# Per-pair slot ranking moved from a vector-engine scan to accumulating PE matmuls over a widened PSUM rank tile

A Trainium2 kernel in raw Bass, reviewed for correctness before it was run.

## The reference

~~~python
import numpy as np
import jax
import jax.numpy as jnp
def _softmax(x, axis=-1):
    return jax.nn.softmax(x, axis=axis)
def _gelu(x):
    return jax.nn.gelu(x, approximate=True)
def _silu(x):
    return jax.nn.silu(x)
def _sigmoid(x):
    return jax.nn.sigmoid(x)
def _layernorm(x, axis=-1, eps=1e-05):
    m = jnp.mean(x, axis=axis, keepdims=True)
    v = jnp.var(x, axis=axis, keepdims=True)
    return (x - m) / jnp.sqrt(v + eps)
def _scatter_add(tgt, idx, src, axis=0):
    return tgt.at[idx].add(src)
def _segment_sum(src, seg, n):
    return jax.ops.segment_sum(src, seg, n)
kernel_name = 'mk_gnn_preln_d1_gnn_r32_bc9a25'
def setup_inputs(seed: int=0):
    np.random.seed(seed)
    _w = jnp.asarray
    def _rec_inputs():
        import jax
        import jax.numpy as jnp
        _gk = jax.random.key(seed)
        x = -0.0005121 + 1.001 * jax.random.normal(jax.random.fold_in(_gk, 1), (3125, 64), jnp.float32)
        _s = jax.random.randint(jax.random.fold_in(_gk, 2), (25000,), 0, 3125, jnp.int32)
        _d = jax.random.randint(jax.random.fold_in(_gk, 3), (25000,), 0, 3125, jnp.int32)
        _loop = jnp.arange(3125, dtype=jnp.int32)
        src = jnp.concatenate([_s, _d, _loop])
        dst = jnp.concatenate([_d, _s, _loop])
        _o = jnp.argsort(dst, stable=True)
        src = src[_o]
        dst = dst[_o]
        edge_attr_64 = 0.000189758 + 1.00013 * jax.random.normal(jax.random.fold_in(_gk, 12), (53125, 64), jnp.float32)
        return (x, src, dst, edge_attr_64)
    x, src, dst, edge_attr_64 = _rec_inputs()
    def _L0_gnn_setup():
        import jax, jax.numpy as jnp
        import numpy as np
        N_NODES = 50000
        N_EDGES = 25000
        IN_NODE = 64
        IN_EDGE = 64
        HIDDEN = 128
        OUT_NODE = 64
        def _linear_params(key, fan_in, fan_out):
            k1, k2 = jax.random.split(key)
            bound = 1.0 / np.sqrt(fan_in)
            W = jax.random.uniform(k1, (fan_out, fan_in), jnp.float32, -bound, bound)
            b = jax.random.uniform(k2, (fan_out,), jnp.float32, -bound, bound)
            return (W, b)
        key = jax.random.key(seed)
        ks = jax.random.split(key, 10)
        src_node_features = jax.random.normal(ks[0], (N_NODES, IN_NODE), jnp.float32)
        edge_index = jax.random.randint(ks[1], (2, N_EDGES), 0, N_NODES, dtype=jnp.int32).astype(jnp.int64)
        edge_attr = jax.random.normal(ks[2], (N_EDGES, IN_EDGE), jnp.float32)
        u = jax.random.normal(ks[3], (1, 16), jnp.float32)
        batch = jnp.zeros((N_NODES,), jnp.int64)
        W1a, b1a = _linear_params(ks[4], IN_NODE + IN_EDGE, HIDDEN)
        W1b, b1b = _linear_params(ks[5], HIDDEN, OUT_NODE)
        W2a, b2a = _linear_params(ks[6], IN_NODE + OUT_NODE, HIDDEN)
        W2b, b2b = _linear_params(ks[7], HIDDEN, OUT_NODE)
        Wr, br = _linear_params(ks[8], OUT_NODE + IN_NODE, OUT_NODE)
        return {'src_node_features': src_node_features, 'edge_index': edge_index, 'edge_attr': edge_attr, 'u': u, 'batch': batch, 'W1a': W1a, 'b1a': b1a, 'W1b': W1b, 'b1b': b1b, 'W2a': W2a, 'b2a': b2a, 'W2b': W2b, 'b2b': b2b, 'Wr': Wr, 'br': br}
    _L0_gnn_all = _L0_gnn_setup()
    _L0_gnn_in = {k: v for k, v in _L0_gnn_all.items() if k in ('u', 'W1a', 'b1a', 'W1b', 'b1b', 'W2a', 'b2a', 'W2b', 'b2b', 'Wr', 'br')}
    del _L0_gnn_all
    return {'x': x, 'src': src, 'dst': dst, 'edge_attr_64': edge_attr_64, 'L0_gnn_u': _L0_gnn_in['u'], 'L0_gnn_W1a': _L0_gnn_in['W1a'], 'L0_gnn_b1a': _L0_gnn_in['b1a'], 'L0_gnn_W1b': _L0_gnn_in['W1b'], 'L0_gnn_b1b': _L0_gnn_in['b1b'], 'L0_gnn_W2a': _L0_gnn_in['W2a'], 'L0_gnn_b2a': _L0_gnn_in['b2a'], 'L0_gnn_W2b': _L0_gnn_in['W2b'], 'L0_gnn_b2b': _L0_gnn_in['b2b'], 'L0_gnn_Wr': _L0_gnn_in['Wr'], 'L0_gnn_br': _L0_gnn_in['br']}
def reference(x, src, dst, edge_attr_64, L0_gnn_u, L0_gnn_W1a, L0_gnn_b1a, L0_gnn_W1b, L0_gnn_b1b, L0_gnn_W2a, L0_gnn_b2a, L0_gnn_W2b, L0_gnn_b2b, L0_gnn_Wr, L0_gnn_br):
    import jax
    import jax.numpy as jnp
    def _L0_gnn_ref(src_node_features, edge_index, edge_attr, u, batch, W1a, b1a, W1b, b1b, W2a, b2a, W2b, b2b, Wr, br):
        import jax, jax.numpy as jnp
        import numpy as np
        N_NODES = 50000
        N_EDGES = 25000
        IN_NODE = 64
        IN_EDGE = 64
        HIDDEN = 128
        OUT_NODE = 64
        def _linear_params(key, fan_in, fan_out):
            k1, k2 = jax.random.split(key)
            bound = 1.0 / np.sqrt(fan_in)
            W = jax.random.uniform(k1, (fan_out, fan_in), jnp.float32, -bound, bound)
            b = jax.random.uniform(k2, (fan_out,), jnp.float32, -bound, bound)
            return (W, b)
        n_nodes = src_node_features.shape[0]
        row, col = (edge_index[0], edge_index[1])
        msg = jnp.concatenate([src_node_features[col], edge_attr], axis=1)
        h = jax.nn.relu(msg @ W1a.T + b1a)
        h = h @ W1b.T + b1b
        sums = jax.ops.segment_sum(h, row, num_segments=n_nodes)
        counts = jax.ops.segment_sum(jnp.ones((h.shape[0],), h.dtype), row, num_segments=n_nodes)
        agg = sums / jnp.maximum(counts, 1.0)[:, None]
        z = jnp.concatenate([src_node_features, agg], axis=1)
        z = jax.nn.relu(z @ W2a.T + b2a)
        z = z @ W2b.T + b2b
        out = jnp.concatenate([z, src_node_features], axis=1) @ Wr.T + br
        return out
    edge_index = jnp.stack([src, dst])
    batch0 = jnp.zeros((3125,), jnp.int32)
    h = jnp.maximum(_layernorm(x, axis=-1), 0.0)
    x = x + _L0_gnn_ref(h, edge_index, edge_attr_64, L0_gnn_u, batch0, L0_gnn_W1a, L0_gnn_b1a, L0_gnn_W1b, L0_gnn_b1b, L0_gnn_W2a, L0_gnn_b2a, L0_gnn_W2b, L0_gnn_b2b, L0_gnn_Wr, L0_gnn_br)
    return x
_drawn_inputs = setup_inputs
def setup_inputs(seed=0):
    import zlib
    import numpy as np
    out = dict(_drawn_inputs(seed))
    spreads = {}
    factors = {'edge_attr_64': 8.0,
     'L0_gnn_W1a': 8.0,
     'L0_gnn_b1a': 31.231,
     'L0_gnn_W1b': 8.0,
     'L0_gnn_b1b': 60.644,
     'L0_gnn_b2a': 28.118,
     'L0_gnn_b2b': 11.325,
     'L0_gnn_br': 4.42}
    for name, (base, spread) in spreads.items():
        noise = np.random.default_rng([zlib.crc32(name.encode()), seed]).standard_normal(out[name].shape)
        drawn = base * np.exp(spread * noise) if base else spread * noise
        out[name] = jnp.asarray(drawn.astype(out[name].dtype))
    for name, factor in factors.items():
        out[name] = (out[name] * factor).astype(out[name].dtype)
    return out
~~~

## The kernel before

This version passed the check below.

Parts that the change does not touch are left out, as marked.

~~~python
import math
from contextlib import ExitStack
import concourse.bass as bass
from concourse import mybir
def gnn_layer(nc, x_chunks, x, src_cols, dst, dst_blocks, dst_cols, edges_T, w_early, w_late, out):
    f32, i32, bf16 = mybir.dt.float32, mybir.dt.int32, mybir.dt.bfloat16
    ALU, ACT, AX = mybir.AluOpType, mybir.ActivationFunctionType, mybir.AxisListType
    N, D = x.shape
    HID = 128
    EP = edges_T.shape[1]
    GE, BE, K = 1024, 512, 8
    NG, NBK, NP = EP // GE, EP // BE, EP // GE // 2
    E_REAL = 53125
    NB, BN = 25, 125
    NQ, PK = NB + 1, 2 * K
    WS, HB = 64, 256
    NW, KW = EP // HB, GE // HB
    LEAD = 26
    STEP, CARRY = N * HB // E_REAL, 17
    assert (STEP * CARRY + 1) * E_REAL == N * HB * CARRY
    def window(i, c):
        j = 2 * KW * i + c
        return STEP * j + j // CARRY - LEAD
    PAD_L, PAD_R = 32, 40
    assert window(0, 0) >= -PAD_L and window(NP - 1, KW - 1) + 2 * WS <= N + PAD_R
    MAGIC = 1.5 * 2 ** 23
    BIG = float(2 ** 18)
    EPS = 1e-5
    PAIRS = [8, 8, 6, 3, 1]
    NPH = len(PAIRS)
    STARTS = [sum(PAIRS[:ph]) for ph in range(NPH + 1)]
    assert STARTS[-1] == NP
    FIRST_GROUP = [2 * STARTS[ph] for ph in range(NPH + 1)]
# ... lines 34 to 36 left out
    C = [math.ceil((expected(ph) + 4 * math.sqrt(expected(ph))) / 128) for ph in range(NPH)]
    ROOM = [32 * math.ceil((C[ph] * 128 - expected(ph) + 4.5 * math.sqrt(expected(ph))) / 32) for ph in range(NPH)]
    LEAST = [C[ph] * 128 - ROOM[ph] for ph in range(NPH)]
    assert all(0 < ROOM[ph] <= min(256, C[ph] * 128) for ph in range(NPH))
    BEGIN = [sum(C[:ph]) * NB * 128 for ph in range(NPH)]
    SLOTS = sum(C) * NB * 128
    RW, SW = HID + 16, HID + 1
    MARK = HID
    X_PARTS = [(0, 2), (2, 9), (9, NB)]
    HALVES = [(0, 112), (112, BN)]
    CLEAR_PIECES = [(0, 7), (7, 13), (13, 19), (19, NB)]
    PAIRS_BEFORE_CLEAR = 2
    EB, DB, WB, PB = 3, 4, 2, 4
    TPR = 12
    RR = 4
    Z_BUCKETS, H_BUCKETS = 4, 4
# ... lines 53 to 64 left out
    ROUNDS_FROM, STEADY_UNTIL, A_GROUP, A_LATE_GROUP = 7, 44, 12, 24
    AFTER_PHASE = 4
# ... lines 67 to 86 left out
    def last_touch(r):
        kind, ph, b0, m = rounds[r]
        return max([q for q in range(r) if rounds[q][0] == "sum" and rounds[q][2] < b0 + m and b0 < rounds[q][2] + rounds[q][3]],
                   default=None)
    with ExitStack() as ctx:
        def sb(name, shape, dt=f32):
            return ctx.enter_context(nc.sbuf_tensor(name, shape, dt))
        def sem(name):
            return ctx.enter_context(nc.semaphore(name))
        ident = sb("ident", [128, 128])
        below = sb("below", [128, 128], bf16)
        not_below = sb("not_below", [128, 128], bf16)
        ones_row = sb("ones_row", [1, 128])
        place = sb("place", [128, 1])
        rec_mark = sb("rec_mark", [128, 1])
        marks = sb("marks", [128, BN])
        bucket_row = sb("bucket_row", [128, NQ])
        restart = sb("restart", [128, NQ, PK])
        base = sb("base", [1, NPH, NQ])
        zeros = sb("zeros", [128, 2 * RW])
        warm = sb("warm", [1, 1])
        we_in = sb("we_in", [128, HID])
        wl = sb("wl", [128, 643])
        wc = sb("wc", [HID, HID])
        w2r = sb("w2r", [HID, D])
        z_bias = sb("z_bias", [HID, 1])
        v_row = sb("v_row", [1, HID])
        w1b, w2a_r, w2a_h, w2b = (wl[0:D, k * 128:(k + 1) * 128] for k in range(4))
        wrz, br, wrh_bias = wl[0:D, 512:512 + D], wl[D:D + 1, 512:512 + D], wl[0:D + 1, 576:576 + D]
        b2b_last = wl[0:D, 642 - D:643]
# ... lines 117 to 126 left out
        starts = sb("starts", [128, 13 * CARRY])
        lane = sb("lane", [128, NP, KW])
        cols_in = sb("cols_in", [NBK, 2, HB], i32)
        block_no = sb("block_no", [NBK, 2])
        col_stat = sb("col_stat", [NBK, 6, 2])
        bad = sb("bad", [1, 16])
        flag = sb("flag", [1, 1], i32)
        src_in = sb("src_in", [128, NG, K], i32)
        srcq = sb("srcq", [128, NG, K])
        srci = sb("srci", [128, NG, K])
        mark = sb("mark", [128, NG, K])
        limit = sb("limit", [128, NG, K])
        eq = sb("eq", [128, NQ, PK])
        incl = sb("incl", [128, NQ, PK])
        slot_t = sb("slot_t", [128, NQ, PK])
        rowcnt = sb("rowcnt", [128, NQ], bf16)
        pos = sb("pos", [128, 3, PK])
        beyond = sb("beyond", [128, PB, K])
        pos_i = sb("pos_i", [128, PB, K], i32)
        region_fill = sb("region_fill", [1, NQ])
        dstb = sb("dstb", [128, DB // 2, GE], i32)
        eo = sb("eo", [128, EB, GE])
        pw = sb("pw", [128, WB, KW, HID])
        pay = sb("pay", [128, PB, K, RW])
        rows = sb("rows", [128, RR, TPR, RW])
        oh2 = sb("oh2", [128, 2, TPR, BN])
        sums = sb("sums", [BN, NB, SW])
        tot = sb("tot", [BN, 2, 3, SW])
# ... lines 155 to 160 left out
        slots_dram = nc.dram_tensor("slots_dram", (SLOTS + 128 * PB * K, RW), f32, kind="Internal").ap()
        proj_dram = nc.dram_tensor("proj_dram", (N, HID), f32, kind="Internal").ap()
        flat_rows = rows[:].rearrange("p r t w -> p (r t w)")
        node_row = flat_rows[:, 0:NB * BN]
        s_row = flat_rows[:, NB * BN:NB * BN + SW]
        pg = flat_rows[:, 3400:3400 + HID]
        s_ea = flat_rows[:, 3600:3600 + HID]
        s_miss = flat_rows[0:1, 3800:3800 + 3 * BN]
        s_onehot = pay[:].rearrange("p u k w -> p (u k w)")[:, 0:NB * BN].rearrange("p (b i) -> p b i", b=NB)
        dst_at = sb("dst_at", [128, 1], i32)
        dst_all = sb("dst_all", [128, NG * K], i32)
        bank = ctx.enter_context(nc.psum_tensor("bank", [128, 8, 512], f32))
        RANK = bank[:, 6, 0:NQ]
        names = dict(
            beyond="overflow_rows_numbered", hp="hT_margins_zeroed", sz="sums_zeroed", zero="zeros_made", pad="row_ends_set", id="identity_made", const="constants_made", v="vector_step",
            xc="x_centered", sq="squares", var="variance_made", sd="deviation", rx="relu_of_centered", h="h_made",
            hTt="h_transposed", hTe="hT_evacuated",
            lane="lanes_made", ones="ones_row_set", pw="window_projected", pc="window_copied",
            wm="weights_combined", we="combined_evacuated",
            oh="onehot_made", H="hidden_made", rl="hidden_relu", pos="slots_ready",
            rc="row_counts", rk="ranks_made", rs="ranks_read", rkd="ranks_moved_on", rkf="ranks_checked",
            bc="windows_checked", bt="check_transposed", ct="counts_transposed", bd="least_count",
            oh2="sum_onehot_made", ag="round_summed", tk="round_taken",
            xh="h_part_made", xhe="h_part_added", zh="z_h_made", zhe="z_h_evacuated",
            sb="mean_made", sT="mean_transposed", sTe="mean_T_evacuated", z="z_made", za="z_added", zr="z_relu",
            o="out_made", oe="out_added", out="out_stored", flag="flag_set")
        S = {k: sem(v) for k, v in names.items()}
# ... lines 188 to 197 left out
        L = {k: sem("slow_" + k) for k in ("dst", "ea", "pg", "H", "r", "hot", "use", "acc", "sums", "stage", "iota", "gate", "p", "pe", "pj",
# ... lines 199 to 213 left out
        ONES_EARLY = X_PARTS[0][1] * BN
# ... lines 215 to 222 left out
        NJ = len(tails)
        OUT_AT = [3, 6, NJ]
        block = ctx.enter_context(nc.Block())
        @block.sync
        def _(sp):
# ... lines 228 to 243 left out
            def load_edge_weights(u):
                sp.dma_start(pw[rest_half(u), u, :, :], w_early[WS + 1:WS + 1 + D, :].unsqueeze(1).to_broadcast((D, KW, HID))).then_inc(s_we[u], 16)
            def clear(ph, piece):
                n = ROOM[ph] // 2
                b0, b1 = CLEAR_PIECES[piece]
                per = slots_dram[BEGIN[ph]:BEGIN[ph] + NB * C[ph] * 128, :].rearrange("(b s) w -> b s w", b=NB)
                sp.dma_start(per[b0:b1, LEAST[ph]:, :].rearrange("b (p t) w -> p b (t w)", t=2),
                             zeros[0:n, :].unsqueeze(1).to_broadcast((n, b1 - b0, 2 * RW))).then_inc(s_fill[ph], 16)
            load_dst(0)
            load_edges(0)
# ... lines 254 to 259 left out
            sp.dma_start(hT[D:D + 1, ONES_EARLY:N].rearrange("o (a p) -> o a p", p=BN),
                         ones_row[:, 0:BN].unsqueeze(1).to_broadcast((1, (N - ONES_EARLY) // BN, BN))).then_inc(s_ones, 16)
            load_dst(2)
            load_edges(2)
# ... lines 264 to 316 left out
        def _(pool):
            G = nc.gpsimd
            def count(t, pattern, first, down):
                return G.iota(t, pattern=pattern, base=first, channel_multiplier=down, allow_small_or_imprecise_dtypes=True)
            G.memset(ident[:], 0.0).then_inc(S["id"], 1)
            count(place[:], [[0, 1]], 0, 1).then_inc(S["ones"], 1)
            count(starts[:].rearrange("p (a b) -> p a b", b=CARRY), [[HB, 13], [STEP, CARRY]], -LEAD, 0).then_inc(S["lane"], 1)
            pool.wait_ge(S["id"], 1)
            G.affine_select(out=ident[:], in_=ident[:], compare_op=ALU.not_equal, fill=1.0, base=0,
                            pattern=[[-1, 128]], channel_multiplier=1).then_inc(S["id"], 1)
            pool.wait_ge(S["id"], 2)
            G.memset(ones_row[:], 1.0).then_inc(S["ones"], 1)
            G.memset(hT[D:D + 1, 0:ONES_EARLY], 1.0).then_inc(S["ones"], 1)
            pool.wait_ge(S["ones"], 3)
            count(bucket_row[:], [[1, NQ]], 0, 0).then_inc(S["const"], 1)
            G.memset(restart[:], 1.0).then_inc(S["id"], 1)
            pool.wait_ge(S["id"], 3)
            G.memset(restart[:, :, 0:1], 0.0).then_inc(S["const"], 1)
            G.memset(below[:], 1.0)
            G.memset(not_below[:], 1.0)
            for ph in range(NPH):
                count(base[:, ph, 0:NB], [[C[ph] * 128, NB]], BEGIN[ph] - 1, 0)
            G.memset(base[:, :, NB:NQ], BIG).then_inc(S["id"], 1)
            pool.wait_ge(S["id"], 4)
            G.affine_select(out=below[:], in_=below[:], compare_op=ALU.is_gt, fill=0.0, base=0,
                            pattern=[[1, 128]], channel_multiplier=-1)
            G.affine_select(out=not_below[:], in_=not_below[:], compare_op=ALU.is_ge, fill=0.0, base=0,
                            pattern=[[-1, 128]], channel_multiplier=1).then_inc(S["const"], 1)
            count(beyond[:], [[128 * K, PB], [128, K]], SLOTS, 1).then_inc(S["beyond"], 1)
            count(block_no[:], [[1, 2]], 0, 2)
            count(rec_mark[:], [[0, 1]], 1, 1)
            count(marks[:], [[1, BN]], 1, 0).then_inc(S["const"], 1)
            pool.wait_ge(S["pad"], 1)
            for g in range(NG):
                u = g % PB
                if g == 2 * PAIRS_BEFORE_CLEAR:
                    pool.wait_ge(s_fill[0], 16 * len(CLEAR_PIECES))
                if g and g % 2 == 0 and g // 2 in STARTS:
                    pool.wait_ge(s_fill[STARTS.index(g // 2)], 16 * len(CLEAR_PIECES))
                pool.wait_ge(S["pos"], g + 1)
                pool.wait_ge(S["rl"], g + 1)
                for k in range(K):
                    pool.indirect_dma_start(out=slots_dram[:, :], out_offset=bass.IndirectOffsetOnAxis(ap=pos_i[:, u, k:k + 1], axis=0),
                                            in_=pay[:, u, k, :], in_offset=None, bounds_check=None).then_inc(s_sc[u], 16)
            pool.wait_ge(S["flag"], 1)
            is_bad = pool.value_load(flag[0:1, 0:1], min_val=0, max_val=1)
            with pool.If(is_bad > 0):
                G.iota(node_row.rearrange("p (b i) -> p b i", b=NB), pattern=[[1, NB], [NB, BN]], base=0, channel_multiplier=0,
                       allow_small_or_imprecise_dtypes=True).then_inc(L["iota"], 1)
                pool.wait_ge(L["pj"], 16)
                for half in range(2):
                    with pool.Fori(0, NG * K) as t:
                        pool.wait_ge(L["stage"], t + (half * NG * K + 1))
                        pool.sem_inc(L["gate"], 1)
                        pool.indirect_dma_start(out=pg, out_offset=None, in_=proj_dram,
                                                in_offset=bass.IndirectOffsetOnAxis(ap=dst_at[:, 0:1], axis=0)).then_inc(L["pg"], 16)
        @block.vector
        def _(dve):
            V = nc.vector
# ... lines 376 to 380 left out
            def center(part):
# ... lines 382 to 385 left out
                V.tensor_tensor(xc[:, b0:b1, :], xs[:, b0:b1, :], stat[:, 0, b0:b1].unsqueeze(2).to_broadcast((BN, b1 - b0, D)),
                                ALU.subtract).then_inc(S["xc"], 1)
            def variance(part):
                b0, b1 = X_PARTS[part]
                dve.wait_ge(S["sq"], part + 1)
                link(V.tensor_reduce(stat[:, 1, b0:b1], ot[:, b0:b1, :], axis=AX.X, op=ALU.add))
                V.tensor_scalar(stat[:, 1, b0:b1], stat[:, 1, b0:b1], 1.0 / D, EPS, ALU.mult, ALU.add).then_inc(S["var"], 1)
            def make_h(part):
                b0, b1 = X_PARTS[part]
# ... lines 395 to 397 left out
                V.tensor_tensor(h[:, b0:b1, :], xc[:, b0:b1, :], stat[:, 3, b0:b1].unsqueeze(2).to_broadcast((BN, b1 - b0, D)),
                                ALU.mult).then_inc(S["h"], 1)
            V.memset(zeros[:], 0.0).then_inc(S["zero"], 1)
            V.memset(hT_all[:, 0:PAD_L], 0.0)
# ... lines 402 to 405 left out
            dve.wait_ge(S["lane"], 1)
            variance(0)
            link(V.tensor_scalar(lane[:], starts[:, 0:NW].rearrange("p (i c) -> p i c", c=2 * KW)[:, :, 0:KW], place[:], None, ALU.add))
            dve.wait_ge(s_src, 16)
            link(V.tensor_scalar(srci[:], src_in[:], 1.0 / NB, 0.5 / NB - 0.5, ALU.mult, ALU.add))
            make_h(0)
            link(V.tensor_scalar(srci[:], srci[:], MAGIC, -MAGIC, ALU.add, ALU.add))
            link(V.tensor_scalar(srci[:], srci[:], float(BN - 1), None, ALU.min))
            link(V.scalar_tensor_tensor(srcq[:], srci[:], -float(NB), src_in[:], ALU.mult, ALU.add))
            def limits(ph):
                g0, g1 = FIRST_GROUP[ph], FIRST_GROUP[ph + 1]
                link(V.tensor_scalar(limit[:, g0:g1, :], srcq[:, g0:g1, :], C[ph] * 128.0, C[ph] * 128 + BEGIN[ph] - 1.0, ALU.mult, ALU.add))
            def by_bucket(a):
                return a.unsqueeze(2).to_broadcast((128, NQ, PK))
            flat = "p b k -> p (b k)"
            def ranks_a(i):
                q = srcq[:, 2 * i:2 * i + 2, :].rearrange("p g k -> p (g k)")
                link(V.tensor_tensor(eq[:], q.unsqueeze(1).to_broadcast((128, NQ, PK)), by_bucket(bucket_row[:]), ALU.is_equal))
                link(V.tensor_tensor_scan(incl[:].rearrange(flat), restart[:].rearrange(flat), eq[:].rearrange(flat), 0.0, ALU.mult, ALU.add))
                if i:
                    dve.wait_ge(S["rkd"], i)
                V.tensor_copy(rowcnt[:], incl[:, :, PK - 1]).then_inc(S["rc"], 1)
            def ranks_b(i):
                dve.wait_ge(S["rk"], i + 1)
                V.tensor_tensor(slot_t[:], incl[:], by_bucket(RANK), ALU.add).then_inc(S["rs"], 1)
                dve.wait_ge(S["rs"], i + 1)
                link(V.tensor_tensor(slot_t[:], slot_t[:], eq[:], ALU.mult))
                link(V.tensor_reduce(pos[:, 0, :], slot_t[:].rearrange("p b k -> p k b"), axis=AX.X, op=ALU.add))
                link(V.tensor_tensor(pos[:, 1, :], pos[:, 0, :], limit[:, 2 * i:2 * i + 2, :].rearrange("p g k -> p (g k)"), ALU.is_gt))
                link(V.scalar_tensor_tensor(pos[:, 2, :], pos[:, 1, :], BIG, pos[:, 0, :], ALU.mult, ALU.add))
                for g in (2 * i, 2 * i + 1):
                    u = g % PB
                    if g >= PB:
                        dve.wait_ge(s_sc[u], scatters_of(u, g))
                    V.tensor_copy(pay[:, u, :, MARK], mark[:, g, :])
                    if g == 0:
                        dve.wait_ge(S["beyond"], 1)
                    V.tensor_tensor(pos_i[:, u, :], pos[:, 2, (g % 2) * K:(g % 2 + 1) * K], beyond[:, u, :], ALU.min).then_inc(S["pos"], 1)
            def onehot(g):
                dve.wait_ge(s_dst[g % DB], 16 * (g // DB + 1))
                if g >= EB:
                    dve.wait_ge(S["H"], g - EB + 1)
                for a in range(KW):
                    p = node_half(g)
                    V.tensor_scalar(eo[p, g % EB, a * HB:(a + 1) * HB], dstb[p, g % DB // 2, a * HB:(a + 1) * HB], lane[p, g // 2, a:a + 1], None,
                                    ALU.is_equal).then_inc(S["oh"], 1)
            def hots(r):
                kind, ph, b0, m = rounds[r]
# ... lines 454 to 458 left out
                for t in range(m * C[ph]):
                    last = V.tensor_scalar(oh2[:, r % 2, t, :], marks[:], rows[:, sum_no[r] % RR, t, MARK:SW], None, ALU.is_equal)
                last.then_inc(S["oh2"], 1)
            def summed(r):
                kind, ph, b0, m = rounds[r]
                return bank[0:BN, 4 + r % 2, 0:m * SW].rearrange("p (v w) -> p v w", w=SW)
            def take(r):
# ... lines 466 to 472 left out
                    V.tensor_tensor(sums[:, b0:b0 + m, :], sums[:, b0:b0 + m, :], summed(r), ALU.add).then_inc(S["tk"], 1)
                elif kind == "h":
                    dve.wait_ge(s_xr, 16 * len(HALVES))
                    V.tensor_tensor(xr[:, b0:b0 + m, :], xr[:, b0:b0 + m, :], bank[0:BN, 4 + r % 2, 0:m * D].rearrange("p (b f) -> p b f", f=D),
                                    ALU.add).then_inc(S["tk"], 1)
                elif kind == "z":
                    V.tensor_scalar(zh[:, b0 * BN:(b0 + m) * BN], bank[:, 4 + r % 2, 0:m * BN], z_bias[:], None, ALU.add).then_inc(S["tk"], 1)
                else:
                    link(V.tensor_reduce(bad[:, 0:1], bank[0:1, 4 + r % 2, 0:NBK], axis=AX.X, op=ALU.max))
                    V.tensor_scalar(bad[:, 0:1], bad[:, 0:1], 0.5, None, ALU.is_gt).then_inc(S["tk"], 1)
            def check_ranks(ph):
                dve.wait_ge(S["rkd"], STARTS[ph + 1])
                link(V.tensor_tensor(region_fill[:], RANK[0:1, :], base[:, ph, :], ALU.subtract))
                link(V.tensor_reduce(bad[:, 2 + 2 * ph:3 + 2 * ph], region_fill[:, 0:NB], axis=AX.X, op=ALU.max))
                link(V.tensor_reduce(bad[:, 3 + 2 * ph:4 + 2 * ph], region_fill[:, 0:NB], axis=AX.X, op=ALU.min))
                link(V.tensor_scalar(bad[:, 2 + 2 * ph:3 + 2 * ph], bad[:, 2 + 2 * ph:3 + 2 * ph], C[ph] * 128 + 0.5, None, ALU.is_gt))
                V.tensor_scalar(bad[:, 3 + 2 * ph:4 + 2 * ph], bad[:, 3 + 2 * ph:4 + 2 * ph], LEAST[ph] - 0.5, None, ALU.is_lt
                                ).then_inc(S["rkf"], 1)
                dve.wait_ge(S["rkf"], ph + 1)
            def check_first_ranks():
                dve.wait_ge(S["rkd"], PAIRS_BEFORE_CLEAR)
                link(V.tensor_tensor(region_fill[:], RANK[0:1, :], base[:, 0, :], ALU.subtract))
                link(V.tensor_reduce(bad[:, 12:13], region_fill[:, 0:NB], axis=AX.X, op=ALU.max))
                link(V.tensor_scalar(bad[:, 12:13], bad[:, 12:13], LEAST[0] + 0.5, None, ALU.is_gt))
            def check_windows():
                dve.wait_ge(s_chk, 16)
                dve.wait_ge(S["const"], 4)
                first = col_stat[:, 2, :]
                V.tensor_reduce(col_stat[:, 0, :], cols_in[:], axis=AX.X, op=ALU.max)
                V.tensor_reduce(col_stat[:, 1, :], cols_in[:], axis=AX.X, op=ALU.min)
                half, upper = col_stat[:, 3, :], col_stat[:, 4, :]
                link(V.tensor_scalar(half, block_no[:], 1.0 / KW, 0.5 / KW - 0.5, ALU.mult, ALU.add))
                link(V.tensor_scalar(half, half, MAGIC, -MAGIC, ALU.add, ALU.add))
                link(V.tensor_scalar(upper, block_no[:], 0.5 / KW, 0.25 / KW - 0.5, ALU.mult, ALU.add))
                link(V.tensor_scalar(upper, upper, MAGIC, -MAGIC, ALU.add, ALU.add))
                link(V.scalar_tensor_tensor(half, upper, -2.0, half, ALU.mult, ALU.add))
                link(V.scalar_tensor_tensor(upper, half, -float(KW), block_no[:], ALU.mult, ALU.add))
                link(V.tensor_scalar(first, upper, 1.0 / CARRY, 0.5 / CARRY - 0.5, ALU.mult, ALU.add))
                link(V.tensor_scalar(first, first, MAGIC, -MAGIC, ALU.add, ALU.add))
                link(V.scalar_tensor_tensor(first, upper, float(STEP), first, ALU.mult, ALU.add))
# ... lines 513 to 517 left out
                link(V.tensor_tensor(col_stat[:, 4, :], col_stat[:, 3, :], col_stat[:, 4, :], ALU.max))
                V.tensor_reduce(col_stat[:, 5, 0:1], col_stat[:, 4, :], axis=AX.X, op=ALU.max).then_inc(S["bc"], 1)
            dve.wait_ge(S["const"], 2)
            ranks_a(0)
            for i in range(NP):
# ... lines 523 to 530 left out
                if i == 0:
# ... lines 532 to 534 left out
                    for ph in range(1, NPH):
                        limits(ph)
                    dve.wait_ge(S["const"], 4)
                    link(V.reciprocal(rec_mark[:], rec_mark[:]))
                if i == 1:
# ... lines 540 to 567 left out
            link(V.tensor_reduce(bad[:, 14:15], bad[:, 2:3 + 2 * NPH], axis=AX.X, op=ALU.max))
            V.tensor_reduce(stat[:, 0, 0:1], sums[:, :, MARK], axis=AX.X, op=ALU.min).then_inc(S["bc"], 1)
            def take_tail(q):
                r, b0, m = tails[q]
# ... lines 572 to 580 left out
                V.tensor_tensor(sbar[:, q % 2, 0:m, :], tot[:, q % 2, 0:m, 0:HID], c[:, 0:m, 2].unsqueeze(2).to_broadcast((BN, m, HID)),
                                ALU.mult).then_inc(S["sb"], 1)
            def add_z(q):
                r, b0, m = tails[q]
# ... lines 585 to 589 left out
            def add_out(q):
                r, b0, m = tails[q]
                dve.wait_ge(S["o"], q + 1)
                V.tensor_tensor(ot[:, b0:b0 + m, :], bank[0:BN, q % 2, 0:m * D].rearrange("p (v f) -> p v f", f=D),
                                xr[:, b0:b0 + m, :], ALU.add).then_inc(S["oe"], 1)
            for q in range(NJ + 3):
                if q + 1 < NJ:
                    hots(NT0 + q + 1)
                if q < NJ:
                    take_tail(q)
                if q == 1:
                    dve.wait_ge(S["ct"], 1)
                    link(V.tensor_reduce(bad[:, 1:2], bank[0:1, 6, 256:256 + BN], axis=AX.X, op=ALU.min))
                    link(V.tensor_scalar(bad[:, 1:2], bad[:, 1:2], 0.5, None, ALU.is_lt))
                    link(V.tensor_tensor(bad[:, 15:16], bad[:, 14:15], bad[:, 1:2], ALU.max))
                    link(V.tensor_tensor(bad[:, 15:16], bad[:, 15:16], bad[:, 0:1], ALU.max))
                    V.tensor_copy(flag[:], bad[:, 15:16]).then_inc(S["bd"], 1)
                if 2 <= q < NJ + 2:
                    add_z(q - 2)
                if 3 <= q:
                    add_out(q - 3)
            dve.wait_ge(S["oe"], NJ)
            dve.wait_ge(S["bd"], 1)
            dve.sem_inc(S["flag"], 1)
            dve.wait_ge(S["flag"], 1)
            is_bad = dve.value_load(flag[0:1, 0:1], min_val=0, max_val=1)
            with dve.If(is_bad > 0):
# ... lines 617 to 623 left out
                for half in range(2):
                    with dve.Fori(0, NG * K) as t:
                        dve.wait_ge(L["use"], t + (half * NG * K + 1))
                        V.tensor_copy(dst_at[:], dst_all[:, bass.ds(t, 1)]).then_inc(L["stage"], 1)
                        V.tensor_scalar(s_onehot[:].rearrange("p b i -> p (b i)"), node_row, src_flat[:, bass.ds(t, 1)], None,
                                        ALU.is_equal).then_inc(L["hot"], 1)
                    dve.wait_ge(L["use"], NG * K * (half + 1) + 1)
                    for b in range(NB):
                        last = V.tensor_copy(sums[:, b, half * 64:half * 64 + 65], slow_acc(b))
                    last.then_inc(L["sums"], 1)
                dve.wait_ge(L["sums"], 2)
                n = [1]
# ... lines 636 to 639 left out
                for b in range(NB):
# ... lines 641 to 644 left out
                    step(V.tensor_scalar(cnt[:, 0, 0, 3:4], sums[:, b, MARK:SW], 0.5, None, ALU.is_lt))
                    V.tensor_scalar(sbar[:, 0, 0, :], sums[:, b, 0:HID], cnt[:, 0, 0, 2:3], None, ALU.mult).then_inc(L["mean"], 1)
                    dve.wait_ge(L["meanT"], b + 1)
                    V.tensor_copy(s_miss[:, 0:BN], bank[0:1, 1, 0:BN])
# ... lines 649 to 654 left out
        def _(act):
            A = nc.scalar
# ... lines 657 to 664 left out
            def deviation(part):
                b0, b1 = X_PARTS[part]
                act.wait_ge(S["var"], part + 1)
                A.activation(stat[:, 2, b0:b1], stat[:, 1, b0:b1], ACT.Sqrt).then_inc(S["sd"], 1)
            def evacuate_hT(part):
                for a in range(parts_after[part - 1] if part else 0, parts_after[part]):
# ... lines 671 to 748 left out
        def _(pe):
            T = nc.tensor
            I = ident
            pe.wait_ge(S["id"], 2)
            def transpose_h(part):
                pe.wait_ge(S["h"], part + 1)
                for a in range(parts_after[part - 1] if part else 0, parts_after[part]):
# ... lines 756 to 758 left out
                    for v in range(n):
                        last = T.transpose(bank[0:D, 4 + a % 2, v * BN:(v + 1) * BN], h[:, b0 + v, :], I[0:BN, 0:BN])
                    last.then_inc(S["hTt"], 1)
            def project_windows(i):
                last_node = min(window(i, KW - 1) + 2 * WS - 1, N - 1)
# ... lines 764 to 771 left out
                for c in range(KW):
                    n0 = PAD_L + window(i, c)
                    last = T.matmul(bank[:, 7, c * HID:(c + 1) * HID], hT_all[:, n0:n0 + 2 * WS], we_in[0:D + 1, :], start=True, stop=True,
                                    skip_group_check=True)
                last.then_inc(S["pw"], 1)
            transpose_h(0)
            pe.wait_ge(s_w[0], 16)
            pe.wait_ge(S["ones"], 3)
            project_windows(0)
            def ranks_from(ph):
                if ph:
                    pe.wait_ge(S["rkf"], ph)
                T.matmul(RANK, ones_row[:], base[:, ph, :], start=True, stop=True, skip_group_check=True)
            def ranks_before(i):
                pe.wait_ge(S["rc"], i + 1)
                T.matmul(RANK, below[:], rowcnt[:], start=False, stop=True, skip_group_check=True).then_inc(S["rk"], 1)
            def ranks_on(i):
                pe.wait_ge(S["rs"], i + 1)
                T.matmul(RANK, not_below[:], rowcnt[:], start=False, stop=True, skip_group_check=True).then_inc(S["rkd"], 1)
            def hidden(g):
                u = g % EB
                if g < WB:
                    pe.wait_ge(s_we[g], 16)
                pe.wait_ge(s_ea_in[u], 16 * (g // EB + 1))
                pe.wait_ge(S["pc"], g + 1)
                if g >= 2:
                    pe.wait_ge(S["rl"], g - 1)
                for k in range(K):
                    a = k // (K // KW)
                    if k % (K // KW) == 0:
                        pe.wait_ge(S["oh"], KW * g + a + 1)
                    last = T.matmul(bank[:, 2 * (g % 2) + k // 4, (k % 4) * HID:(k % 4 + 1) * HID], eo[:, u, k * 128:(k + 1) * 128],
                                    pw[:, g % WB, a, :], start=True, stop=True, skip_group_check=True)
                last.then_inc(S["H"], 1)
            def sum_round(r):
                kind, ph, b0, m = rounds[r]
# ... lines 808 to 826 left out
                else:
                    pe.wait_ge(S["bc"], 1)
                    last = T.transpose(o[0:1, 0:NBK], col_stat[:, 5, 0:1], I[0:NBK, 0:NBK])
                last.then_inc(S["ag"], 1)
            pe.wait_ge(S["const"], 3)
            ranks_from(0)
            ranks_before(0)
            for i in range(NP):
                for g in (2 * i, 2 * i + 1):
# ... lines 836 to 849 left out
                    if g == 6:
# ... lines 851 to 856 left out
                        T.matmul(bank[0:D + 1, 4, 256:256 + D], b2b_last, wrz, start=True, stop=False, skip_group_check=True)
                        T.matmul(bank[0:D + 1, 4, 256:256 + D], I[D:D + 1, 0:D + 1], br, start=False, stop=True, skip_group_check=True).then_inc(S["wm"], 1)
                    for r in after[g]:
                        sum_round(r)
            for r in left_over:
                sum_round(r)
            def transposes(q):
# ... lines 864 to 869 left out
                for v in range(m):
                    last = T.transpose(bank[:, 7, v * BN:(v + 1) * BN], sbar[:, q % 2, v, :], I[0:BN, 0:BN])
                last.then_inc(S["sT"], 1)
            def z1(q):
                r, b0, m = tails[q]
# ... lines 875 to 877 left out
                if q >= 2:
                    pe.wait_ge(S["za"], q - 1)
                T.matmul(bank[:, 2 + q % 2, 0:m * BN], wc[:], sbarT[:, q % 2, 0:m * BN], start=True, stop=True).then_inc(S["z"], 1)
            def outs(q):
                r, b0, m = tails[q]
                pe.wait_ge(S["zr"], q + 1)
                if q >= 2:
                    pe.wait_ge(S["oe"], q - 1)
                for v in range(m):
                    last = T.matmul(bank[0:BN, q % 2, v * D:(v + 1) * D], z1T[:, q % 2, v * BN:(v + 1) * BN], w2r[:], start=True, stop=True,
                                    skip_group_check=True)
                last.then_inc(S["o"], 1)
            for q in range(NJ + 3):
                if q < NJ:
                    sum_round(NT0 + q)
                if q == 0:
                    pe.wait_ge(S["bc"], 2)
                    pe.wait_ge(S["rkf"], NPH)
                    T.transpose(bank[0:1, 6, 256:256 + BN], stat[:, 0, 0:1], I[0:BN, 0:BN]).then_inc(S["ct"], 1)
                if 1 <= q <= NJ:
                    transposes(q - 1)
                if 2 <= q <= NJ + 1:
                    z1(q - 2)
                if 3 <= q:
                    outs(q - 3)
            pe.wait_ge(S["flag"], 1)
            is_bad = pe.value_load(flag[0:1, 0:1], min_val=0, max_val=1)
            with pe.If(is_bad > 0):
                for b in range(NB):
                    if b >= 2:
                        pe.wait_ge(L["pe"], b - 1)
                    T.matmul(bank[0:BN, b % 2, 0:HID], hT[:, b * BN:(b + 1) * BN], we_in[0:D + 1, :], start=True, stop=True).then_inc(L["p"], 1)
                pe.wait_ge(L["pe"], NB)
                for half in range(2):
                    def slow_tile(t, first):
                        pe.wait_ge(L["ea"], t * 16 + (half * NG * K * 16 + 16))
                        pe.wait_ge(L["pg"], t * 16 + (half * NG * K * 16 + 16))
                        T.matmul(bank[:, 0, 0:HID], s_ea[WS:128, :], pw[WS:128, 0, 0, :], start=True, stop=False, skip_group_check=True)
                        T.matmul(bank[:, 0, 0:HID], I[:], pg, start=False, stop=True, skip_group_check=True).then_inc(L["H"], 1)
                        pe.wait_ge(L["r"], t + (half * NG * K + 1))
                        pe.wait_ge(L["hot"], t + (half * NG * K + 1))
                        for b in range(NB):
                            last = T.matmul(slow_acc(b), s_onehot[:, b, :], s_row[:, half * 64:half * 64 + 65], start=(first and b % 7 == 0),
                                            stop=False, skip_group_check=True)
                        last.then_inc(L["use"], 1)
                    if half:
                        pe.wait_ge(L["sums"], 1)
# ... lines 925 to 927 left out
                for b in range(NB):
# ... lines 929 to 932 left out
                    T.matmul(bank[:, 2, 0:BN], wc[:], sbarT[:, 0, 0:BN], start=True, stop=False, skip_group_check=True)
                    T.matmul(bank[:, 2, 0:BN], v_row[:], s_miss[:, 0:BN], start=False, stop=True, skip_group_check=True).then_inc(L["z"], 1)
                    pe.wait_ge(L["zr"], b + 1)
                    T.matmul(bank[0:BN, 3, 0:D], z1T[:, 0, 0:BN], w2r[:], start=True, stop=True).then_inc(L["o"], 1)
def kernel(**inputs):
    import numpy as np
# ... lines 939 to 943 left out
    N, D = x.shape
    E = src.shape[0]
    EP = -(-E // 2048) * 2048
# ... lines 947 to 970 left out
    for name, a in host.items():
        a = np.ascontiguousarray(a)
        arrays[f"in_{name}"] = a
        args.append(nc.dram_tensor(f"in_{name}", a.shape, mybir.dt.from_np(a.dtype), kind="ExternalInput").ap())
    args.append(nc.dram_tensor("out_0", x.shape, mybir.dt.float32, kind="ExternalOutput").ap())
# ... lines 976 to 979 left out
~~~

## The change

The change takes the prefix scan over the sixteen columns of a pair off the vector engine. The vector engine now makes only the bucket one-hot and its sums by two and by four, all in bf16 and double-buffered. The PE accumulates in PSUM, for every column and bucket, how many edges come earlier, with triangular and all-ones matmuls. One multiply by the one-hot and one reduction then give each edge's slot. A second set of matmuls advances every column's count to the end of the pair.

~~~diff
--- before.py
+++ after.py
@@ -100,9 +100,9 @@
         place = sb("place", [128, 1])
         rec_mark = sb("rec_mark", [128, 1])
         marks = sb("marks", [128, BN])
         bucket_row = sb("bucket_row", [128, NQ])
-        restart = sb("restart", [128, NQ, PK])
+        all_rows = sb("all_rows", [128, 128], bf16)
         base = sb("base", [1, NPH, NQ])
         zeros = sb("zeros", [128, 2 * RW])
         warm = sb("warm", [1, 1])
         we_in = sb("we_in", [128, HID])
@@ -135,12 +135,12 @@
         srcq = sb("srcq", [128, NG, K])
         srci = sb("srci", [128, NG, K])
         mark = sb("mark", [128, NG, K])
         limit = sb("limit", [128, NG, K])
-        eq = sb("eq", [128, NQ, PK])
-        incl = sb("incl", [128, NQ, PK])
-        slot_t = sb("slot_t", [128, NQ, PK])
-        rowcnt = sb("rowcnt", [128, NQ], bf16)
+        eq_all = sb("eq", [128, 2, PK, NQ], bf16)
+        twos_all = sb("twos", [128, 2, PK // 2, NQ], bf16)
+        fours_all = sb("fours", [128, 2, PK // 4, NQ], bf16)
+        slot_t = sb("slot_t", [128, PK, NQ])
         pos = sb("pos", [128, 3, PK])
         beyond = sb("beyond", [128, PB, K])
         pos_i = sb("pos_i", [128, PB, K], i32)
         region_fill = sb("region_fill", [1, NQ])
@@ -169,9 +169,9 @@
         s_onehot = pay[:].rearrange("p u k w -> p (u k w)")[:, 0:NB * BN].rearrange("p (b i) -> p b i", b=NB)
         dst_at = sb("dst_at", [128, 1], i32)
         dst_all = sb("dst_all", [128, NG * K], i32)
         bank = ctx.enter_context(nc.psum_tensor("bank", [128, 8, 512], f32))
-        RANK = bank[:, 6, 0:NQ]
+        RANK = bank[:, 6, 0:PK * NQ].rearrange("p (k b) -> p k b", b=NQ)
         names = dict(
             beyond="overflow_rows_numbered", hp="hT_margins_zeroed", sz="sums_zeroed", zero="zeros_made", pad="row_ends_set", id="identity_made", const="constants_made", v="vector_step",
             xc="x_centered", sq="squares", var="variance_made", sd="deviation", rx="relu_of_centered", h="h_made",
             hTt="h_transposed", hTe="hT_evacuated",
@@ -328,17 +328,15 @@
             G.memset(ones_row[:], 1.0).then_inc(S["ones"], 1)
             G.memset(hT[D:D + 1, 0:ONES_EARLY], 1.0).then_inc(S["ones"], 1)
             pool.wait_ge(S["ones"], 3)
             count(bucket_row[:], [[1, NQ]], 0, 0).then_inc(S["const"], 1)
-            G.memset(restart[:], 1.0).then_inc(S["id"], 1)
-            pool.wait_ge(S["id"], 3)
-            G.memset(restart[:, :, 0:1], 0.0).then_inc(S["const"], 1)
+            G.memset(all_rows[:], 1.0).then_inc(S["const"], 1)
             G.memset(below[:], 1.0)
             G.memset(not_below[:], 1.0)
             for ph in range(NPH):
                 count(base[:, ph, 0:NB], [[C[ph] * 128, NB]], BEGIN[ph] - 1, 0)
             G.memset(base[:, :, NB:NQ], BIG).then_inc(S["id"], 1)
-            pool.wait_ge(S["id"], 4)
+            pool.wait_ge(S["id"], 3)
             G.affine_select(out=below[:], in_=below[:], compare_op=ALU.is_gt, fill=0.0, base=0,
                             pattern=[[1, 128]], channel_multiplier=-1)
             G.affine_select(out=not_below[:], in_=not_below[:], compare_op=ALU.is_ge, fill=0.0, base=0,
                             pattern=[[-1, 128]], channel_multiplier=1).then_inc(S["const"], 1)
@@ -414,24 +412,23 @@
             link(V.scalar_tensor_tensor(srcq[:], srci[:], -float(NB), src_in[:], ALU.mult, ALU.add))
             def limits(ph):
                 g0, g1 = FIRST_GROUP[ph], FIRST_GROUP[ph + 1]
                 link(V.tensor_scalar(limit[:, g0:g1, :], srcq[:, g0:g1, :], C[ph] * 128.0, C[ph] * 128 + BEGIN[ph] - 1.0, ALU.mult, ALU.add))
-            def by_bucket(a):
-                return a.unsqueeze(2).to_broadcast((128, NQ, PK))
-            flat = "p b k -> p (b k)"
             def ranks_a(i):
                 q = srcq[:, 2 * i:2 * i + 2, :].rearrange("p g k -> p (g k)")
-                link(V.tensor_tensor(eq[:], q.unsqueeze(1).to_broadcast((128, NQ, PK)), by_bucket(bucket_row[:]), ALU.is_equal))
-                link(V.tensor_tensor_scan(incl[:].rearrange(flat), restart[:].rearrange(flat), eq[:].rearrange(flat), 0.0, ALU.mult, ALU.add))
-                if i:
-                    dve.wait_ge(S["rkd"], i)
-                V.tensor_copy(rowcnt[:], incl[:, :, PK - 1]).then_inc(S["rc"], 1)
+                eq, twos, fours = eq_all[:, i % 2], twos_all[:, i % 2], fours_all[:, i % 2]
+                if i >= 2:
+                    dve.wait_ge(S["rkd"], i - 1)
+                link(V.tensor_tensor(eq, q.unsqueeze(2).to_broadcast((128, PK, NQ)), bucket_row[:].unsqueeze(1).to_broadcast((128, PK, NQ)), ALU.is_equal))
+                eq_two = eq.rearrange("p (m s) b -> p m s b", s=2)
+                link(V.tensor_tensor(twos, eq_two[:, :, 0, :], eq_two[:, :, 1, :], ALU.add))
+                twos_two = twos.rearrange("p (m s) b -> p m s b", s=2)
+                V.tensor_tensor(fours, twos_two[:, :, 0, :], twos_two[:, :, 1, :], ALU.add).then_inc(S["rc"], 1)
             def ranks_b(i):
                 dve.wait_ge(S["rk"], i + 1)
-                V.tensor_tensor(slot_t[:], incl[:], by_bucket(RANK), ALU.add).then_inc(S["rs"], 1)
+                V.tensor_tensor(slot_t[:], RANK, eq_all[:, i % 2], ALU.mult).then_inc(S["rs"], 1)
                 dve.wait_ge(S["rs"], i + 1)
-                link(V.tensor_tensor(slot_t[:], slot_t[:], eq[:], ALU.mult))
-                link(V.tensor_reduce(pos[:, 0, :], slot_t[:].rearrange("p b k -> p k b"), axis=AX.X, op=ALU.add))
+                link(V.tensor_reduce(pos[:, 0, :], slot_t[:], axis=AX.X, op=ALU.add))
                 link(V.tensor_tensor(pos[:, 1, :], pos[:, 0, :], limit[:, 2 * i:2 * i + 2, :].rearrange("p g k -> p (g k)"), ALU.is_gt))
                 link(V.scalar_tensor_tensor(pos[:, 2, :], pos[:, 1, :], BIG, pos[:, 0, :], ALU.mult, ALU.add))
                 for g in (2 * i, 2 * i + 1):
                     u = g % PB
@@ -481,18 +478,18 @@
                     link(V.tensor_reduce(bad[:, 0:1], bank[0:1, 4 + r % 2, 0:NBK], axis=AX.X, op=ALU.max))
                     V.tensor_scalar(bad[:, 0:1], bad[:, 0:1], 0.5, None, ALU.is_gt).then_inc(S["tk"], 1)
             def check_ranks(ph):
                 dve.wait_ge(S["rkd"], STARTS[ph + 1])
-                link(V.tensor_tensor(region_fill[:], RANK[0:1, :], base[:, ph, :], ALU.subtract))
+                link(V.tensor_tensor(region_fill[:], RANK[0:1, 0, :], base[:, ph, :], ALU.subtract))
                 link(V.tensor_reduce(bad[:, 2 + 2 * ph:3 + 2 * ph], region_fill[:, 0:NB], axis=AX.X, op=ALU.max))
                 link(V.tensor_reduce(bad[:, 3 + 2 * ph:4 + 2 * ph], region_fill[:, 0:NB], axis=AX.X, op=ALU.min))
                 link(V.tensor_scalar(bad[:, 2 + 2 * ph:3 + 2 * ph], bad[:, 2 + 2 * ph:3 + 2 * ph], C[ph] * 128 + 0.5, None, ALU.is_gt))
                 V.tensor_scalar(bad[:, 3 + 2 * ph:4 + 2 * ph], bad[:, 3 + 2 * ph:4 + 2 * ph], LEAST[ph] - 0.5, None, ALU.is_lt
                                 ).then_inc(S["rkf"], 1)
                 dve.wait_ge(S["rkf"], ph + 1)
             def check_first_ranks():
                 dve.wait_ge(S["rkd"], PAIRS_BEFORE_CLEAR)
-                link(V.tensor_tensor(region_fill[:], RANK[0:1, :], base[:, 0, :], ALU.subtract))
+                link(V.tensor_tensor(region_fill[:], RANK[0:1, 0, :], base[:, 0, :], ALU.subtract))
                 link(V.tensor_reduce(bad[:, 12:13], region_fill[:, 0:NB], axis=AX.X, op=ALU.max))
                 link(V.tensor_scalar(bad[:, 12:13], bad[:, 12:13], LEAST[0] + 0.5, None, ALU.is_gt))
             def check_windows():
                 dve.wait_ge(s_chk, 16)
@@ -598,9 +595,9 @@
                 if q < NJ:
                     take_tail(q)
                 if q == 1:
                     dve.wait_ge(S["ct"], 1)
-                    link(V.tensor_reduce(bad[:, 1:2], bank[0:1, 6, 256:256 + BN], axis=AX.X, op=ALU.min))
+                    link(V.tensor_reduce(bad[:, 1:2], bank[0:1, 6, 0:BN], axis=AX.X, op=ALU.min))
                     link(V.tensor_scalar(bad[:, 1:2], bad[:, 1:2], 0.5, None, ALU.is_lt))
                     link(V.tensor_tensor(bad[:, 15:16], bad[:, 14:15], bad[:, 1:2], ALU.max))
                     link(V.tensor_tensor(bad[:, 15:16], bad[:, 15:16], bad[:, 0:1], ALU.max))
                     V.tensor_copy(flag[:], bad[:, 15:16]).then_inc(S["bd"], 1)
@@ -780,15 +777,31 @@
             project_windows(0)
             def ranks_from(ph):
                 if ph:
                     pe.wait_ge(S["rkf"], ph)
-                T.matmul(RANK, ones_row[:], base[:, ph, :], start=True, stop=True, skip_group_check=True)
+                T.matmul(RANK, ones_row[:], base[:, ph, :].unsqueeze(1).to_broadcast((1, PK, NQ)), start=True, stop=True, skip_group_check=True)
+            def count_on(out, lhsT, rhs):
+                return T.matmul(out, lhsT, rhs, start=False, stop=True, skip_group_check=True)
             def ranks_before(i):
+                eq, twos, fours = eq_all[:, i % 2], twos_all[:, i % 2], fours_all[:, i % 2]
                 pe.wait_ge(S["rc"], i + 1)
-                T.matmul(RANK, below[:], rowcnt[:], start=False, stop=True, skip_group_check=True).then_inc(S["rk"], 1)
+                count_on(RANK, below[:], eq)
+                count_on(RANK.rearrange("p (m s) b -> p m s b", s=2)[:, :, 1, :], all_rows[:], eq.rearrange("p (m s) b -> p m s b", s=2)[:, :, 0, :])
+                count_on(RANK.rearrange("p (f t s) b -> p f t s b", t=2, s=2)[:, :, 1, :, :], all_rows[:],
+                         twos.rearrange("p (f t) b -> p f t b", t=2)[:, :, 0, :].unsqueeze(2).to_broadcast((128, PK // 4, 2, NQ)))
+                for f in range(PK // 4 - 1):
+                    last = count_on(RANK[:, 4 * f + 4:PK, :], all_rows[:], fours[:, f:f + 1, :].to_broadcast((128, PK - 4 * f - 4, NQ)))
+                last.then_inc(S["rk"], 1)
             def ranks_on(i):
+                eq, twos, fours = eq_all[:, i % 2], twos_all[:, i % 2], fours_all[:, i % 2]
                 pe.wait_ge(S["rs"], i + 1)
-                T.matmul(RANK, not_below[:], rowcnt[:], start=False, stop=True, skip_group_check=True).then_inc(S["rkd"], 1)
+                count_on(RANK, not_below[:], eq)
+                count_on(RANK.rearrange("p (m s) b -> p m s b", s=2)[:, :, 0, :], all_rows[:], eq.rearrange("p (m s) b -> p m s b", s=2)[:, :, 1, :])
+                count_on(RANK.rearrange("p (f t s) b -> p f t s b", t=2, s=2)[:, :, 0, :, :], all_rows[:],
+                         twos.rearrange("p (f t) b -> p f t b", t=2)[:, :, 1, :].unsqueeze(2).to_broadcast((128, PK // 4, 2, NQ)))
+                for f in range(1, PK // 4):
+                    last = count_on(RANK[:, 0:4 * f, :], all_rows[:], fours[:, f:f + 1, :].to_broadcast((128, 4 * f, NQ)))
+                last.then_inc(S["rkd"], 1)
             def hidden(g):
                 u = g % EB
                 if g < WB:
                     pe.wait_ge(s_we[g], 16)
@@ -892,9 +905,9 @@
                     sum_round(NT0 + q)
                 if q == 0:
                     pe.wait_ge(S["bc"], 2)
                     pe.wait_ge(S["rkf"], NPH)
-                    T.transpose(bank[0:1, 6, 256:256 + BN], stat[:, 0, 0:1], I[0:BN, 0:BN]).then_inc(S["ct"], 1)
+                    T.transpose(bank[0:1, 6, 0:BN], stat[:, 0, 0:1], I[0:BN, 0:BN]).then_inc(S["ct"], 1)
                 if 1 <= q <= NJ:
                     transposes(q - 1)
                 if 2 <= q <= NJ + 1:
                     z1(q - 2)
~~~

## The check

The check is the build for the chip, then a run in the instruction-level simulator with its race detector on. The run must end, and the outputs must be finite and agree with the reference within bounds. The ways it can end:

A. it passes
B. a data race: two accesses to the same memory (SBUF, PSUM or DRAM) that nothing orders, a PSUM bank conflict among them
C. a semaphore race: a wait that different increments can meet, or an increment or clear that is not ordered with a wait and can change what the wait sees
D. deadlock or hang: instructions wait on each other for ever, whether the build finds the cycle, the simulator stops, or the run times out
E. NaN or inf turns up in an output or on the way
F. wrong values: finite, but they differ from the reference by more than the check allows
G. a read of memory that was never written or still holds another tile's data, or an access out of bounds
H. the build refuses the kernel: no space, an operand or instruction that the hardware rules do not allow, or a check of the builder such as low-precision accumulation
I. the chip stops the program with an error

## The review, before the run

**PSUM bank 6.** `RANK` grows to 16 × 26 = 416 fp32 columns, which fits one 2 KiB bank. `ranks_from` writes all 416 with `start=True`; every `count_on` uses `start=False`. By the accumulation rule of the Trainium skill's PSUM page, the partial-column matmuls then add. The count transpose now lands at `bank[0:1, 6, 0:BN]`, over old ranks, but after `pe.wait_ge(S["rkf"], NPH)`. Safe.

**PE against vector engine on RANK.** `ranks_b` waits `rk` for i+1, `ranks_on` waits `rs` for i+1, and `ranks_before(i+1)` waits `rc` for i+2. `rk`, `rs`, `rc` and `rkd` still rise once per pair. Safe.

**Double-buffered `eq_all`, `twos_all`, `fours_all`.** Trip i reuses the half of trip i-2. Its last PE reader is `ranks_on(i-2)`, which brings `rkd` to i-1, exactly what `dve.wait_ge(S["rkd"], i - 1)` asks. The wait is weaker than the old one, so it adds no cycle.

**Pool constants.** `id` now reaches 3 and the wait was lowered to 3. `const` still goes 1 to 4. `all_rows` is set before `const` 3, for which the PE waits.

**Shapes and dtypes.** The matmul APs have at most three free dims, and N is at most 416. `slot_t` takes one PSUM input. The bf16 counts reach 4 at most, so they are exact. SBUF use falls.

**Advance to the pair's end.** For k = 4f+2t+s, `below` plus `not_below` covers column k. The `eq`, `twos` and `fours` terms of the two functions cover the other fifteen columns once each. The total is right, so `check_ranks` sees true fills.

**The slot itself: least trust.** The old slot was `incl + RANK`. `incl` was an inclusive scan, so an edge counted itself, and the base was made one short to suit: `BEGIN[ph] - 1`. `limit` agrees, with rank 1 at `BEGIN` and rank C·128 at the last slot.

The new slot is `RANK * eq` with no `incl`. `below` is still built with `compare_op=ALU.is_gt` on j - p, so it is 1 only for j > p and the matmul counts strictly earlier rows. The other terms add only earlier columns. The edge itself is never counted, yet the base line is unchanged. Every slot is therefore one too low.

- Phase 0, bucket 0: `BEGIN[0]` is 0, so the first edge gets -1 + 0 = -1.
- `is_gt` against the limit does not catch -1, and `ALU.min` with `beyond` keeps it, so `pos_i` holds -1. With 128 rows over 25 buckets, the first scatter (g = 0, k = 0) almost surely carries it.
- `indirect_dma_start` into `slots_dram` is then given row -1, which lies outside the tensor.
- Every other bucket's first edge goes to the last slot of the region before it, so its row is summed into the wrong node. That is about 25 edges in each of five phases.
- In phase 0 those slots are in the cleared tail (`LEAST[ph]:`). Groups 0 to 3 scatter before the pool waits on `s_fill[0]`, so the write is also unordered with the clear.
- Phase 4's bucket 0 writes the last slot of phase 3's bucket 24, with no visible order against that phase's loads.

The guards do not save it. Fill counts are right, and the minimum node count stays above 0.5 because degrees are about 17, so the slow path is not taken.

The cure is a base of `BEGIN[ph]`, or an inclusive `below` with a strict `not_below`; with an inclusive rank, base and limit stay right.

**Which failure comes first.** The -1 row is met when the first scatter resolves its addresses, before any output exists. If the simulator wraps a negative row instead, the result is a race with the clear or misplaced edges.

A 5%, B 14%, C 1%, D 2%, E 2%, F 25%, G 46%, H 3%, I 2%.

Forecast: G

## The result

The version failed with a data race.

~~~text
RaceCondition: Single-core race (core 0)
WRITE(slots_dram) without proper synchronization with prior op WRITE(slots_dram) that updates regions_cleared_0 to 32, but this WRITE only waited on regions_cleared_0 >= 0. Both are SDMA packets (numbered per (queue, engine) ring, over the whole run, in the order their producers registered them): prior is packets on HWDGE queue of SP (qSPDynamicHW) engines 0,1,2,3,4,5,6,7,8,9,10,11,12,13,14,15 (#18 on engine 0); current is packet #0 on SWDGE queue 0 (qPoolDynamic) engine 0: different DMA queues, and nothing but a waited semaphore orders packets across queues. Remedy: wait the earlier DMA's sem [cut]
Prior Instruction I-72 :  SP DMACopy out=[dt.float32@slots_dram_set+847872:[[288, 128], [110592, 6], [1, 288]]] in=[dt.float32@zeros_set:[[288, 128], [0, 6], [1, 288]]] queue=qSPDynamicHW mode=Copy oob_is_err=True cce_op=AluOpType.bypass single_packet=False ant_dge_precooked=True  update:S[regions_cleared_0]+=16
Current Instruction I-511 :  PL DMACopy out=[dt.float32@slots_dram_set:[[144, 71296], [1, 144]]] in=[dt.float32@pay_set:[[4608, 128], [1, 144]], dt.int32@pos_i_set:[[32, 128], [1, 1]], R[Pool_last_index_509]] queue=qPoolDynamic mode=Copy oob_is_err=True cce_op=AluOpType.bypass single_packet=False ant_dge_precooked=False  update:S[rows_scattered_0]+=16
~~~

## The repair

A later version passed the same check. Against the failing version:

~~~diff
--- before.py
+++ after.py
@@ -327,19 +327,19 @@
             pool.wait_ge(S["id"], 2)
             G.memset(ones_row[:], 1.0).then_inc(S["ones"], 1)
             G.memset(hT[D:D + 1, 0:ONES_EARLY], 1.0).then_inc(S["ones"], 1)
             pool.wait_ge(S["ones"], 3)
             count(bucket_row[:], [[1, NQ]], 0, 0).then_inc(S["const"], 1)
             G.memset(all_rows[:], 1.0).then_inc(S["const"], 1)
             G.memset(below[:], 1.0)
             G.memset(not_below[:], 1.0)
             for ph in range(NPH):
-                count(base[:, ph, 0:NB], [[C[ph] * 128, NB]], BEGIN[ph] - 1, 0)
+                count(base[:, ph, 0:NB], [[C[ph] * 128, NB]], BEGIN[ph], 0)
             G.memset(base[:, :, NB:NQ], BIG).then_inc(S["id"], 1)
             pool.wait_ge(S["id"], 3)
             G.affine_select(out=below[:], in_=below[:], compare_op=ALU.is_gt, fill=0.0, base=0,
                             pattern=[[1, 128]], channel_multiplier=-1)
             G.affine_select(out=not_below[:], in_=not_below[:], compare_op=ALU.is_ge, fill=0.0, base=0,
                             pattern=[[-1, 128]], channel_multiplier=1).then_inc(S["const"], 1)
             count(beyond[:], [[128 * K, PB], [128, K]], SLOTS, 1).then_inc(S["beyond"], 1)
             count(block_no[:], [[1, 2]], 0, 2)
             count(rec_mark[:], [[0, 1]], 1, 1)
~~~

## Why

**The fault.** The old slot was the sum of an inclusive scan, `incl`, and `RANK`, so an edge counted itself. The base was made one short to suit: `count(base[:, ph, 0:NB], [[C[ph] * 128, NB]], BEGIN[ph] - 1, 0)`. The new slot is `V.tensor_tensor(slot_t[:], RANK, eq_all[:, i % 2], ALU.mult)`, with no inclusive part. `below` keeps only j > p (`compare_op=ALU.is_gt`), and the other `count_on` terms of `ranks_before` add only earlier columns. Every slot is therefore one too low.

**From there to the message.** The prior instruction writes `slots_dram` from element 847872, and a row is `RW` = 144 elements.

- 847872 / 144 = row 5888. The bucket stride is 110592 / 144 = 768 rows, so C[0] is 6. The access takes 128 × 2 = 256 rows in each of 6 buckets.
- With `LEAST[0]` = 768 - 256 = 512, row 5888 is 7 × 768 + 512. This is `clear(0, 1)`, the piece `(7, 13)`: rows 512 to 767 of buckets 7 to 12. "regions_cleared_0" is `s_fill[0]`.
- The first edge of bucket b in phase 0 gets row 768·b - 1, which is row 767 of bucket b - 1. For buckets 8 to 13 that row lies inside this piece; for bucket 8 it is 6143.

The current instruction is packet #0 of the Pool queue and updates `rows_scattered_0`. The Pool stream shows no DMA before its scatter loop, so this is g = 0, k = 0. Column 0 has no earlier columns, so each bucket's first edge in it takes the short slot.

The Pool reaches `pool.wait_ge(s_fill[0], 16 * len(CLEAR_PIECES))` only at g == 4. Hence "only waited on regions_cleared_0 >= 0". The two writes overlap, run on different queues, and nothing orders them.

The early scatters were in the passing version too. They are safe there because the first two pairs stay under row `LEAST[0]` of their own bucket. `check_first_ranks` guards that, but it tests `RANK` minus `base`, so an offset in the base cancels and the test cannot see it.

**The repair.** The one changed line starts the base at `BEGIN[ph]`. A strict count of earlier edges then gives slots from `BEGIN[ph]` upward. Early scatters leave the cleared tails again, and the late wait is enough as before.

This is a cure: no wait was added, and the rows themselves are now right. `limit`, `check_ranks` and `check_first_ranks` need no change. The limit was already the last slot's number, and the two checks take differences from the base. The widened `RANK`, the double-buffered one-hots, the `id` and `const` counts and the moved count transpose are unchanged in the later version that passed.

**Not settled.** The message does not name the colliding row, nor say why this piece is reported rather than `(0, 7)`, which holds row 767 of bucket 0. Bucket 0's first edge should have asked for row -1. Whether the simulator met that row, and what it would have done, is not shown. The effect of the misplaced edges on the output, and the writes across phase boundaries, were not seen.

## On a chip

Yes: the skill's page "DMA: Bandwidth & Descriptors" says only a completion semaphore orders such DMAs, so the clear could wipe the scattered row with zeros. By the code, even a harmless order would leave each bucket's first edge of a phase in the region before its own, except in phase 0's bucket 0, whose row -1 would lie outside the tensor; what the chip does with that row is not shown.

## The review in hindsight

The review named the cause, the colliding writes and the cure, but chose another letter: G at 46% against B at 14%.

The step that went wrong is "The -1 row is met when the first scatter resolves its addresses, before any output exists. If the simulator wraps a negative row instead, the result is a race with the clear or misplaced edges." This assumed that the range check speaks before the race check, and made the race depend on the fate of row -1.

The race does not depend on it. The same scatter, g = 0 and k = 0, also carries the first edges of up to 24 other buckets, and each of those lands in a cleared tail. The review had said as much a few lines earlier: "Groups 0 to 3 scatter before the pool waits on `s_fill[0]`". So one DMA almost surely held both faults: one bad row for G and up to 24 for B. With the race detector known to be on, B deserved at least an equal share. Nothing in the printed code fixes which check reports first.

The deciding step, comparing a strict `below` with the unchanged `BEGIN[ph] - 1`, was right.

## What to carry to other kernels

When a count changes from inclusive to exclusive, recheck every constant tuned to the old convention: base, limit and guards. A guard that subtracts the same base cannot see an offset in it. Where a scatter may run before a clear because their rows are disjoint, an index off by one can become a data race. If one DMA carries several faults, weigh each check that could speak first.
